# A change to a kernel

A Trainium2 kernel in raw Bass. Each change is traced through the code before it is run; then its result is given, and at the end why.

## The inputs

From the reference program:

~~~python
kernel_name = 'mk_xattn_ffn_d2_seqx_r8_f9e1e2'
~~~

The reference program's inputs, by name, type and shape:

~~~text
x: float32 [8, 128, 256]
ctx_2048: float32 [8, 128, 256]
L0_xattn_theta_w: float32 [64, 128]
L0_xattn_theta_b: float32 [64]
L0_xattn_phi_w: float32 [64, 128]
L0_xattn_phi_b: float32 [64]
L0_xattn_g_w: float32 [64, 128]
L0_xattn_g_b: float32 [64]
L0_xattn_ln_gamma: float32 [64, 256]
L0_xattn_ln_beta: float32 [64, 256]
L0_xattn_out_w: float32 [128, 64]
L0_xattn_out_b: float32 [128]
L0_ffn_w_gate: float32 [1024, 256]
L0_ffn_w_up: float32 [1024, 256]
L0_ffn_w_down: float32 [256, 1024]
L1_xattn_Wq: float32 [256, 256]
L1_xattn_bq: float32 [256]
L1_xattn_Wkv: float32 [256, 512]
L1_xattn_bkv: float32 [512]
L1_xattn_Wp: float32 [256, 256]
L1_xattn_bp: float32 [256]
L1_ffn_w1: float32 [1024, 256]
L1_ffn_b1: float32 [1024]
L1_ffn_gamma: float32 [1024]
L1_ffn_beta: float32 [1024]
L1_ffn_w2: float32 [256, 1024]
L1_ffn_b2: float32 [256]
~~~

## The kernel

This version passes the check below. Parts that the changes do not touch are left out, as marked.

~~~python
from contextlib import ExitStack
import numpy as np
import concourse.bass as bass
from concourse import mybir
ALU = mybir.AluOpType
ACT = mybir.ActivationFunctionType
AX = mybir.AxisListType
F32 = mybir.dt.float32
BF16 = mybir.dt.bfloat16
I16 = mybir.dt.int16
P = 128
T = 8
NP = T // 2
D = 256
F = 1024
FC = F // P
L = 64
H = 16
HD = D // H
NK = T * P
SLOT = 64
EPS = 1e-5
QMIN = 1e-8
LN255 = float(np.log(255.0))
TINY = 2.0 ** -100
U = T * H
RND_LAG = 2
MOVE_LAG = 3
DVE_MOVE_LAG = 4
TR_LAG = 5
AV_LAG = 7
O_LAG = 6
MOVE_EVERY = 5
GATE_BANKS = (4, 5, 0, 1)
UP_BANKS = (6, 7, 2, 3)
ROWS = ["bq", "bk", "bp", "b2"]
WIDE_ROWS = ["b1", "gamma", "beta"]
def by_dve(u):
    return u % MOVE_EVERY == 0
def moved_by_dve(u):
    return u // MOVE_EVERY + 1
def build(nc, x, ctx_in, att_w, out_w, gam_bet, cols, ident, hada, blk, rows, wide_rows, w_gate, w_up, w_down,
          wq, wkv, wp, w1, w2, out):
    with ExitStack() as stack:
        def sb(name, shape, dt=F32):
            return stack.enter_context(nc.sbuf_tensor(name, shape, dt))
        def sem(name):
            return stack.enter_context(nc.semaphore(name))
# ... lines 49 to 51 left out
        x1 = sb("x1", [P, T, D])
        xn = sb("xn", [P, T, D])
        x2, x3 = xc, xs
# ... lines 55 to 58 left out
        idf = sb("idf", [P, P])
# ... lines 60 to 63 left out
        mhalf = sb("mhalf", [P, T])
        row = sb("row", [P, len(ROWS) * D])
        rowv = {n: row[:, D * i:D * i + D] for i, n in enumerate(ROWS)}
        wqs = sb("wqs", [P, 2, D])
        wkvs = sb("wkvs", [P, 2, 2 * D])
        wps = sb("wps", [P, 2, D])
        stage = sb("stage", [P, 2, 2 * F])
# ... lines 71 to 73 left out
        wmean = sb("wmean", [P, 5])
        wrec = sb("wrec", [P, 5])
        st = sb("st", [P, T, 2, 6])
        mv = sb("mv", [P, 4, T, 2])
        ve = sb("ve", [P, 4, T])
        rstd = sb("rstd", [P, 4, T])
        small = sb("small", [P, 24, T])
        am, amr, sd, fac, ymx, ycl, yrc, yqs, ydq, nmr = (small[:, i, :] for i in range(10))
        ra = sb("ra", [P, 9 * 1024])
        thph = ra[:, 0:2048].rearrange("p (j n) -> p j n", j=NP)
        gsb = ra[:, 2048:2560].rearrange("p (b n) -> p b n", b=2)
        prob = ra[:, 2560:4608].rearrange("p (b n) -> p b n", b=2)
# ... lines 86 to 92 left out
        rb = sb("rb", [P, 12 * 1024])
# ... lines 94 to 109 left out
        qz = [rb[:, 1024 * b:1024 * b + 1024].bitcast(BF16).rearrange("p (j e n) -> p j e n", e=2, n=P) for b in range(2)]
        osb = rb[:, 2048:4096].rearrange("p (t n) -> p t n", t=T)
        oT = rb[:, 7168:7680].rearrange("p (b c n) -> p b c n", b=2, c=2)
        hA = [rb[:, 1024 * b:1024 * b + 1024] for b in range(2)]
        hB = [rb[:, 2048 + 1024 * b:3072 + 1024 * b] for b in range(2)]
        wide = rb[:, 4096:7168]
        rowv.update({n: wide[:, F * i:F * i + F] for i, n in enumerate(WIDE_ROWS)})
        hC = [rb[:, 8192 + 1024 * b:9216 + 1024 * b] for b in range(2)]
        xqi = sb("xqi", [P, 2, 2 * D], I16)
        xqb = sb("xqb", [P, 2, 2 * D], BF16)
        xqT = sb("xqT", [P, 2, NK], BF16)
# ... lines 121 to 124 left out
        yi = sB[:, :].bitcast(I16).rearrange("p (b n) -> p b n", b=2)
# ... lines 126 to 136 left out
        va = sb("va", [P, 3, 2])
# ... lines 138 to 141 left out
        ps = stack.enter_context(nc.psum_tensor("ps", [P, 8 * 512], F32))
        def bank(b, n=1):
            return ps[:, b * 512:(b + n) * 512]
        def bank16(b):
            return bank(b).bitcast(BF16)
        ld_x = [sem(f"ld_x{j}") for j in range(NP)]
        ld_c = [sem(f"ld_c{j}") for j in range(NP)]
        ld_att, ld_const, ld_row, ld_kvw, ld_qpw = (sem(n) for n in
                                                    ("ld_att", "ld_const", "ld_row", "ld_kvw", "ld_qpw"))
        ld_wide = sem("ld_wide")
# ... lines 152 to 169 left out
        xq_done, xq_tr, xq_tr_sb = sem("xq_done"), sem("xq_tr"), sem("xq_tr_sb")
# ... lines 171 to 180 left out
        s_ps, s_max, s_bias, s_exp, s_round, s_tr, s_tr_dve, s_tr_act, s_av = (
            sem(n) for n in ("s_ps", "s_max", "s_bias", "s_exp", "s_round", "s_tr", "s_tr_dve", "s_tr_act", "s_av"))
        o_norm, o_tr, o_tr_sb, p_ps, x3_done, x2b = (
            sem(n) for n in ("o_norm", "o_tr", "o_tr_sb", "p_ps", "x3_done", "x2b"))
        f_ps, f_h, f_gelu, f_st, f_rstd, f_norm, f_scale, f_int, f_bf, f_tr, f_tr_sb, f_dn, f_out, x3b = (
            sem(n) for n in ("f_ps", "f_h", "f_gelu", "f_st", "f_rstd", "f_norm", "f_scale", "f_int", "f_bf",
                             "f_tr", "f_tr_sb", "f_dn", "f_out", "x3b"))
        x_d = x.rearrange("b p d -> p b d")
        c_d = ctx_in.rearrange("b p d -> p b d")
        o_d = out.rearrange("b p d -> p b d")
        w_d = [w_gate, w_up, w_down, w1, w2]
        GATE, UP, DOWN, W1, W2 = range(5)
        def mixing(hf, level):
            src = (inter[:, hf, :, :], mixed, inter[:, hf, :, :])[level]
            dst = (mixed, inter[:, hf, :, :], mixes[hf])[level]
            split = dict(b=2, c=FC >> (level + 1))
            return tuple(v.rearrange("p (a b c) n -> p a b (c n)", **split) for v in (src, dst))
        def wslot(i):
            return stage[:, i % 2, :]
        def pair(buf, j):
            return buf[:, 2 * j:2 * j + 2, :]
        block = stack.enter_context(nc.Block())
        @block.sync
        def _(sp):
            sp.dma_start(attw[:, :], att_w).then_inc(ld_att, 16)
            for j in range(NP):
                sp.dma_start(pair(xs, j), pair(x_d, j)).then_inc(ld_x[j], 16)
                sp.dma_start(pair(cx, j), pair(c_d, j)).then_inc(ld_c[j], 16)
            sp.dma_start(wkvs[:, :, :], wkv).then_inc(ld_kvw, 16)
            for i in range(2):
                sp.dma_start(wslot(i), w_d[i]).then_inc(ld_w[i], 16)
            sp.dma_start(wqs[:, :, :], wq).then_inc(ld_qpw, 16)
            sp.dma_start(wps[:, :, :], wp).then_inc(ld_qpw, 16)
            for i in range(2, 5):
                sp.wait_ge(w_int, i - 1)
                sp.dma_start(wslot(i), w_d[i]).then_inc(ld_w[i], 16)
            sp.wait_ge(q_four, NP)
            sp.dma_start(wide, wide_rows.to_broadcast([P, wide.shape[1]])).then_inc(ld_wide, 16)
            sp.wait_ge(qz_zero, 1)
            for t in range(T):
                sp.wait_ge(q_tr_sb, t + 1)
                if t >= 2:
                    sp.wait_ge(s_ps, H * (t - 1))
                for e in range(2):
                    r = slice(SLOT * e, SLOT * e + SLOT)
                    sp.dma_start(qz[t % 2][r, :, e, :], qT[r, t, :, :]).then_inc(q_pad[t % 2], 16)
            for t in range(T):
                sp.wait_ge(f_out, t + 1)
                sp.dma_start(o_d[:, t, :], xn[:, t, :]).then_inc(out_done, 16)
            sp.wait_ge(out_done, 16 * T)
        @block.gpsimd
        def _(pool):
            link_n = [0]
            def link(ins):
                link_n[0] += 1
                ins.then_inc(pool_link, 1)
                pool.wait_ge(pool_link, link_n[0])
            def rsqrt(src, tmp, dst, n, done):
                link(nc.gpsimd.tensor_scalar(tmp, src, EPS, 1.0, ALU.add, ALU.mult))
                nc.gpsimd.tensor_tensor(dst, tmp, mhalf[:, 0:n], ALU.pow).then_inc(done, 1)
            def ln(stage_i, j):
                pool.wait_ge(ln_stats, NP * stage_i + j + 1)
                rsqrt(mv[:, stage_i, 2 * j:2 * j + 2, 1], ve[:, stage_i, 2 * j:2 * j + 2],
                      rstd[:, stage_i, 2 * j:2 * j + 2], 2, ln_rstd)
# ... lines 245 to 282 left out
            for j in range(NP):
                pool.wait_ge(x2_done, 2 * j + 2)
                pool.wait_ge(ld_row, 16)
                nc.gpsimd.tensor_tensor(pair(x1, j), pair(x2, j),
                                        rowv["bp"].unsqueeze(1).to_broadcast([P, 2, D]), ALU.add).then_inc(x2b, 1)
            pool.wait_ge(q_ps, NP)
            nc.gpsimd.memset(rb[:, 0:2048], 0.0).then_inc(qz_zero, 1)
            for u in range(T * H):
                t, h = divmod(u, H)
                pool.wait_ge(s_max, u + 1)
                nc.gpsimd.tensor_scalar(eb[:, u % 3:u % 3 + 1], nm[:, u % 3:u % 3 + 1], sq[:, t, h:h + 1],
                                        LN255, ALU.mult, ALU.add).then_inc(s_bias, 1)
            for j in range(NP):
                ln(3, j)
            for j in range(NP):
                pool.wait_ge(x3_done, 2 * j + 2)
                nc.gpsimd.tensor_tensor(pair(x1, j), pair(x3, j),
                                        rowv["b2"].unsqueeze(1).to_broadcast([P, 2, D]), ALU.add).then_inc(x3b, 1)
            for t in range(T):
                pool.wait_ge(f_st, t + 1)
                rsqrt(ydq[:, t:t + 1], ve[:, 0, t:t + 1], yqs[:, t:t + 1], 1, f_rstd)
        @block.scalar
        def _(act):
            A = nc.scalar.activation
            act.dma_start(idf[:, :], ident).then_inc(ld_const, 16)
            act.dma_start(col[:, :], cols).then_inc(ld_const, 16)
            act.dma_start(gb[:, :, :], gam_bet).then_inc(ld_const, 16)
# ... lines 310 to 314 left out
            def thph_out(j):
                act.wait_ge(a_thph, j + 1)
                b = bank(4 + j % 2)
                A(thph[:, j, 0:D], b[:, 0:D], ACT.Identity, bias=col[:, 0:1])
                A(thph[:, j, D:2 * D], b[:, D:2 * D], ACT.Identity, bias=col[:, 1:2]).then_inc(a_thph_sb, 1)
# ... lines 320 to 338 left out
            def w_sums(i):
                act.wait_ge(ld_w[i], 16)
                A(tern[:, i, :], wslot(i), ACT.Abs, accum_out=wsum[:, i:i + 1]).then_inc(w_abs, 1)
# ... lines 342 to 362 left out
            def ctxT_out(j):
                act.wait_ge(c_t, j + 1)
                A(ctxT[:, :, D * j:D * j + D], bank(j % 2).rearrange("p (c n) -> p c n", c=2),
                  ACT.Copy).then_inc(c_t_sb, 1)
# ... lines 367 to 379 left out
            def vT_out(c):
                act.wait_ge(v_ps, c + 1)
                A(vT[:, c, :], bank(6, 2), ACT.Identity, bias=col[:, 4 + c:5 + c]).then_inc(v_sb, 1)
# ... lines 383 to 393 left out
            def sB_out(j):
                act.wait_ge(sb_ps, j + 1)
                A(sB[:, D * j:D * j + D], bank(2 + j % 2)[:, 0:D], ACT.Identity,
                  scale=wmean[:, GATE:GATE + 1]).then_inc(sb_done, 1)
# ... lines 398 to 417 left out
            def n_out(j):
                act.wait_ge(n_tr, j + 1)
                A(xn3T[:, :, D * j:D * j + D], bank(j % 2).rearrange("p (c n) -> p c n", c=2),
                  ACT.Copy).then_inc(n_tr_sb, 1)
            def qT_out(t):
                act.wait_ge(q_tr, t + 1)
                A(qT[:, t, :, :], bank16(4 + t % 2).rearrange("p (j n) -> p j n", j=H // 2),
                  ACT.Copy).then_inc(q_tr_sb, 1)
# ... lines 426 to 432 left out
            def o_out(t):
                act.wait_ge(o_tr, t + 1)
                if t >= 2:
                    act.wait_ge(p_ps, t - 1)
                for c in range(2):
                    ins = A(oT[:, t % 2, c, :], bank(t % 2)[:, P * c:P * c + P], ACT.Identity, scale=va[:, 1, c:c + 1])
                ins.then_inc(o_tr_sb, 1)
            for u in range(U + MOVE_LAG):
                if u < U:
                    t, h = divmod(u, H)
# ... lines 443 to 447 left out
                    A(esc[u % 3], bank(2 * (u % 3), 2), ACT.Exp, bias=eb[:, u % 3:u % 3 + 1], scale=sq[:, t, h:h + 1],
                      accum_out=es[:, t % 2, h:h + 1]).then_inc(s_exp, 1)
                w = u - MOVE_LAG
                if 0 <= w < U and not by_dve(w):
                    act.wait_ge(s_tr, w + 1)
                    if w >= 3:
                        act.wait_ge(s_av, w - 2)
                    A(rT[w % 3].bitcast(F32), bank(6), ACT.Copy).then_inc(s_tr_act, 1)
            for t in range(T):
                o_out(t)
            def gelu(t):
                act.wait_ge(f_h, t + 1)
                if t >= 2:
                    act.wait_ge(f_norm, t - 1)
                A(hB[t % 2], hA[t % 2], ACT.Gelu).then_inc(f_gelu, 1)
            def f_round(t):
                act.wait_ge(f_scale, t + 1)
                if t >= 2:
                    act.wait_ge(f_bf, t - 1)
                A(yi[:, t % 2, :], hC[t % 2], ACT.Identity, scale=yrc[:, t:t + 1]).then_inc(f_int, 1)
            for t in range(T + 1):
                if t < T:
                    gelu(t)
                if t >= 1:
                    f_round(t - 1)
        @block.vector
        def _(dve):
            V = nc.vector
            link_n = [0]
            def link(ins):
                link_n[0] += 1
                ins.then_inc(dve_link, 1)
                dve.wait_ge(dve_link, link_n[0])
            def ln_statistics(stage_i, j, src):
                for t in (2 * j, 2 * j + 1):
                    ins = V.bn_stats(st[:, t, 0, :], src[:, t, :])
                link(ins)
                for t in (2 * j, 2 * j + 1):
                    ins = V.bn_aggr(mv[:, stage_i, t, :], st[:, t, 0, :])
                ins.then_inc(ln_stats, 1)
            def ln_apply(stage_i, j, src):
                dve.wait_ge(ln_rstd, NP * stage_i + j + 1)
                for t in (2 * j, 2 * j + 1):
                    ins = V.tensor_scalar(xn[:, t, :], src[:, t, :], mv[:, stage_i, t, 0:1],
                                          rstd[:, stage_i, t:t + 1], ALU.subtract, ALU.mult)
                ins.then_inc(ln_out, 1)
# ... lines 494 to 498 left out
            def a_maximum(j):
                dve.wait_ge(a_sc, j + 1)
                V.tensor_reduce(nmax[:, j % 2, :], bank(2 * (j % 2), 2).rearrange("p (i n) -> p i n", i=4), AX.X,
                                ALU.max, negate=True).then_inc(a_max, 1)
# ... lines 503 to 609 left out
            def v_out(c):
                dve.wait_ge(v_tr, c + 1)
                V.tensor_copy(vq[:, :, P * c:P * c + P],
                              bank16(6 + c).rearrange("p (t n) -> p t n", t=T)).then_inc(v_tr_sb, 1)
# ... lines 614 to 619 left out
            def w_scales(i):
                dve.wait_ge(w_tot, i + 1)
                link(V.tensor_scalar(wmean[:, i:i + 1], bank(7)[:, 256 + i:257 + i], 1.0 / (D * F), EPS, ALU.mult, ALU.max))
                V.reciprocal(wrec[:, i:i + 1], wmean[:, i:i + 1]).then_inc(w_scale, 1)
            def w_clip(i):
                dve.wait_ge(w_int, i + 1)
                V.tensor_scalar(tern[:, i, :], wint[:, :], 1.0, -1.0, ALU.min, ALU.max).then_inc(w_tern, 1)
# ... lines 627 to 629 left out
            def quantise_tokens(j, levels, n):
                dve.wait_ge(ln_out, NP * (1 if levels == 128.0 else 3) + j + 1)
                tj = slice(2 * j, 2 * j + 2)
                link(V.tensor_reduce(am[:, tj], pair(xn, j), AX.X, ALU.max, apply_absolute_value=True))
                link(V.tensor_scalar(am[:, tj], am[:, tj], EPS, None, ALU.max))
                link(V.reciprocal(amr[:, tj], am[:, tj]))
                if n >= 2:
                    dve.wait_ge(xq_tr, n - 1)
                for i in range(2):
                    t = 2 * j + i
                    ins = V.tensor_scalar(xqi[:, n % 2, D * i:D * i + D], xn[:, t, :], amr[:, t:t + 1], levels,
                                          ALU.mult, ALU.mult)
                link(ins)
                V.tensor_scalar(xqb[:, n % 2, :], xqi[:, n % 2, :], 127.0, None, ALU.min).then_inc(xq_done, 1)
            def xqT_out(j, n, b):
                dve.wait_ge(xq_tr, n + 1)
                V.tensor_copy(xqT[:, :, D * j:D * j + D], b.rearrange("p (c n) -> p c n", c=2)).then_inc(xq_tr_sb, 1)
            def token_scales(j):
                tj = slice(2 * j, 2 * j + 2)
# ... lines 649 to 717 left out
            def y_residual(t):
                dve.wait_ge(dn_ps, t + 1)
                V.scalar_tensor_tensor(out=x2[:, t, :], in0=bank(6 + t % 2)[:, 0:D], scalar=ydq[:, t:t + 1],
                                       in1=x1[:, t, :], op0=ALU.mult, op1=ALU.add).then_inc(x2_done, 1)
# ... lines 722 to 734 left out
            def q_quant4(j):
                dve.wait_ge(q_ps, j + 1)
                link(quantise_rows(bank(2 + j % 2).rearrange("p (b n) -> p b n", b=2), rowv["bq"], j, 0.25,
                                   sq[:, 2 * j:2 * j + 2, :].rearrange("p t h -> p (t h)"), ki))
                if j >= 2:
                    dve.wait_ge(q_tr, 2 * (j - 1))
                v = k3[j % 2].rearrange("p (a s d) -> p a s d", s=4, d=HD)
                kq = ki.rearrange("p (a d) -> p a d", d=HD)
                for s in range(4):
                    ins = V.tensor_scalar(v[:, :, s, :], kq, 127.0, -127.0, ALU.min, ALU.max)
                ins.then_inc(q_four, 1)
# ... lines 746 to 749 left out
                ln_apply(2, j, x2)
            for j in range(NP):
                q_quant4(j)
            def o_scale(t):
                dve.wait_ge(s_av, H * t + H)
                if t >= 1:
                    dve.wait_ge(o_norm, t)
                link(V.reciprocal(er[:, :], es[:, t % 2, :]))
                V.tensor_tensor(osb[:, t, :].rearrange("p (h d) -> p h d", h=H),
                                bank(7)[:, 0:D].rearrange("p (h d) -> p h d", h=H),
                                er[:, :].unsqueeze(2).to_broadcast([P, H, HD]), ALU.mult).then_inc(o_norm, 1)
            def o_residual(t):
                dve.wait_ge(p_ps, t + 1)
                dve.wait_ge(x2b, t // 2 + 1)
                V.tensor_tensor(x3[:, t, :], bank(2 + t % 2)[:, 0:D], x1[:, t, :], ALU.add).then_inc(x3_done, 1)
            for u in range(U + DVE_MOVE_LAG):
                if u < U:
                    dve.wait_ge(s_ps, u + 1)
# ... lines 768 to 778 left out
                if 0 <= w < U:
                    dve.wait_ge(s_exp, w + 1)
                    if w >= 3:
                        dve.wait_ge(s_tr, w - 2)
                    V.tensor_scalar(rq[w % 3], esc[w % 3], 255.0, TINY, ALU.min, ALU.max).then_inc(s_round, 1)
                if u >= H + O_LAG and (u - O_LAG) % H == 0:
                    o_scale((u - O_LAG) // H - 1)
            o_scale(T - 1)
            for t in range(T):
                o_residual(t)
            for j in range(NP):
                dve.wait_ge(x3_done, 2 * j + 2)
                ln_statistics(3, j, x3)
            for j in range(NP):
                ln_apply(3, j, x3)
                quantise_tokens(j, 127.0, NP + j)
                tj = slice(2 * j, 2 * j + 2)
                link(V.tensor_scalar(sd[:, tj], am[:, tj], wmean[:, W1:W1 + 1], 1.0 / 127.0, ALU.mult, ALU.mult))
                if j >= 1:
                    xqT_out(j - 1, NP + j - 1, bank16(6 + (j - 1) % 2)[:, 0:512])
            xqT_out(NP - 1, 2 * NP - 1, bank16(6 + (NP - 1) % 2)[:, 0:512])
            dve.wait_ge(ld_wide, 16)
            def f_bias(t):
                dve.wait_ge(f_ps, t + 1)
                if t >= 2:
                    dve.wait_ge(f_gelu, t - 1)
                V.scalar_tensor_tensor(out=hA[t % 2], in0=bank(2 + 2 * (t % 2), 2), scalar=sd[:, t:t + 1],
                                       in1=rowv["b1"], op0=ALU.mult, op1=ALU.add).then_inc(f_h, 1)
            def f_stats(t):
                dve.wait_ge(f_gelu, t + 1)
                V.bn_stats(st[:, t, 0, :], hB[t % 2][:, 0:512])
                link(V.bn_stats(st[:, t, 1, :], hB[t % 2][:, 512:1024]))
                link(V.bn_aggr(mv[:, 0, t, :], st[:, t, :, :].rearrange("p a b -> p (a b)")))
                V.tensor_copy(ydq[:, t:t + 1], mv[:, 0, t, 1:2]).then_inc(f_st, 1)
            def f_affine(t):
                if t >= 2:
                    dve.wait_ge(f_int, t - 1)
                link(V.scalar_tensor_tensor(out=hC[t % 2], in0=hB[t % 2], scalar=mv[:, 0, t, 0:1],
                                            in1=rowv["gamma"], op0=ALU.subtract, op1=ALU.mult))
                dve.wait_ge(f_rstd, t + 1)
                link(V.scalar_tensor_tensor(out=hC[t % 2], in0=hC[t % 2], scalar=yqs[:, t:t + 1],
                                            in1=rowv["beta"], op0=ALU.mult, op1=ALU.add))
                c = slice(t, t + 1)
                V.tensor_reduce(ymx[:, c], hC[t % 2], AX.X, ALU.max, apply_absolute_value=True).then_inc(f_norm, 1)
                dve.wait_ge(f_norm, t + 1)
                link(V.tensor_scalar(ycl[:, c], ymx[:, c], EPS, None, ALU.max))
                V.tensor_scalar(fac[:, c], ycl[:, c], wmean[:, W2:W2 + 1], 1.0 / 127.0, ALU.mult, ALU.mult)
                link(V.reciprocal(nmr[:, c], ycl[:, c]))
                V.tensor_scalar(yrc[:, c], nmr[:, c], 127.0, None, ALU.mult).then_inc(f_scale, 1)
            def f_to_bf(t):
                dve.wait_ge(f_int, t + 1)
                if t >= 2:
                    dve.wait_ge(f_tr, t - 1)
                V.tensor_scalar(yb[:, t % 2, :], yi[:, t % 2, :], 127.0, None, ALU.min).then_inc(f_bf, 1)
            def fT_out(t):
                dve.wait_ge(f_tr, t + 1)
                if t >= 2:
                    dve.wait_ge(f_dn, t - 1)
                V.tensor_copy(yT[:, t % 2, :], bank16(t % 2)).then_inc(f_tr_sb, 1)
            def f_residual(t):
                dve.wait_ge(f_dn, t + 1)
                dve.wait_ge(x3b, t // 2 + 1)
                V.scalar_tensor_tensor(out=xn[:, t, :], in0=bank(6 + t % 2)[:, 0:D],
                                       scalar=fac[:, t:t + 1], in1=x1[:, t, :], op0=ALU.mult,
                                       op1=ALU.add).then_inc(f_out, 1)
            for t in range(T + 2):
                if t < T:
                    f_bias(t)
                if 1 <= t <= T:
                    f_affine(t - 1)
                if t < T:
                    f_stats(t)
                if 1 <= t <= T:
                    f_to_bf(t - 1)
                    fT_out(t - 1)
                if t >= 2:
                    f_residual(t - 2)
        @block.tensor
        def _(pe):
            M = nc.tensor.matmul
            TR = nc.tensor.transpose
# ... lines 860 to 1021 left out
            def w_total(i):
                pe.wait_ge(w_abs, i + 1)
                pe.wait_ge(const_set, 1)
                M(bank(7)[:, 256 + i:257 + i], ones[:, :], wsum[:, i:i + 1], start=True, stop=True).then_inc(w_tot, 1)
            pe.wait_ge(v_tr_sb, 2)
            for i in range(3):
                w_total(i)
            def token_transposes(j, n, b):
                pe.wait_ge(xq_done, n + 1)
                if j >= 2:
                    pe.wait_ge(xq_tr_sb, n - 1)
                for c in range(2):
                    for i in range(2):
                        ins = TR(b[:, D * c + P * i:D * c + P * i + P], xqb[:, n % 2, D * i + P * c:D * i + P * c + P],
                                 idb[:, :])
                ins.then_inc(xq_tr, 1)
            def gate_scale(j):
                pe.wait_ge(d_diag, j + 1)
                if j >= 2:
                    pe.wait_ge(sb_done, j - 1)
                for i in range(2):
                    ins = M(bank(2 + j % 2)[:, P * i:P * i + P], ones[:, :], diag[:, i, :], start=True, stop=True)
                ins.then_inc(sb_ps, 1)
# ... lines 1045 to 1069 left out
            def wide_transposes(t, ready, freed, b, done):
                pe.wait_ge(ready, t + 1)
                if t >= 2:
                    pe.wait_ge(freed, t - 1)
                for c in range(FC):
                    ins = TR(b[:, P * c:P * c + P], yb[:, t % 2, P * c:P * c + P], idb[:, :])
                ins.then_inc(done, 1)
            def down(t, w, ready, freed, b, done):
                pe.wait_ge(ready, t + 1)
                if t >= 2:
                    pe.wait_ge(freed, t - 1)
                for c in range(FC):
                    ins = M(b, yT[:, t % 2, P * c:P * c + P], tern[:, w, D * c:D * c + D], start=(c == 0),
                            stop=(c == FC - 1))
                ins.then_inc(done, 1)
# ... lines 1085 to 1141 left out
            def scores(u):
                t, h = divmod(u, H)
                if h == 0:
                    pe.wait_ge(q_pad[t % 2], 32 * (t // 2 + 1))
                if u >= 3:
                    pe.wait_ge(s_exp, u - 2)
                for hf in range(2):
                    ins = M(bank(2 * (u % 3) + hf), qz[t % 2][:, h // 2, h % 2, :], kT[:, h // 2, 512 * hf:512 * hf + 512],
                            start=True, stop=True)
                ins.then_inc(s_ps, 1)
            def moved(u):
                if by_dve(u):
                    pe.wait_ge(s_tr_dve, moved_by_dve(u))
                else:
                    pe.wait_ge(s_tr_act, u + 1 - moved_by_dve(u))
            def round_transposes(u):
                pe.wait_ge(s_round, u + 1)
                if u >= 1:
                    moved(u - 1)
                for c in range(T):
                    ins = TR(bank16(6)[:, P * c:P * c + P], rq[u % 3][:, P * c:P * c + P], idb[:, :])
                ins.then_inc(s_tr, 1)
            def attend(u):
                t, h = divmod(u, H)
                moved(u)
                if h == 0 and t >= 1:
                    pe.wait_ge(o_norm, t)
                for c in range(T):
                    ins = M(bank(7)[:, HD * h:HD * h + HD], rT[u % 3][:, P * c:P * c + P],
                            vq[:, c, HD * h:HD * h + HD], start=(c == 0), stop=(c == T - 1))
                ins.then_inc(s_av, 1)
            def o_transposes(t):
                pe.wait_ge(o_norm, t + 1)
                if t >= 2:
                    pe.wait_ge(o_tr_sb, t - 1)
                for c in range(2):
                    ins = TR(bank(t % 2)[:, P * c:P * c + P], osb[:, t, P * c:P * c + P], idf[:, :])
                ins.then_inc(o_tr, 1)
            def o_project(t):
                pe.wait_ge(o_tr_sb, t + 1)
                if t >= 2:
                    pe.wait_ge(x3_done, t - 1)
                for k in range(2):
                    ins = M(bank(2 + t % 2)[:, 0:D], oT[:, t % 2, k, :], wps[:, k, :], start=(k == 0), stop=(k == 1))
                ins.then_inc(p_ps, 1)
            pe.wait_ge(q_four, NP)
            pe.wait_ge(q_tr_sb, T)
            pe.wait_ge(x2_done, T)
            for u in range(U + AV_LAG):
                if u < U:
                    scores(u)
                if 0 <= u - TR_LAG < U:
                    round_transposes(u - TR_LAG)
                if 0 <= u - AV_LAG < U:
                    attend(u - AV_LAG)
            pe.wait_ge(s_exp, U)
            for t in range(T + 1):
                if t < T:
                    o_transposes(t)
                if t >= 1:
                    o_project(t - 1)
            def widen(t):
                pe.wait_ge(xq_tr_sb, NP + t // 2 + 1)
                if t >= 2:
                    pe.wait_ge(f_h, t - 1)
                for hf in range(2):
                    for k in range(2):
                        ins = M(bank(2 + 2 * (t % 2) + hf), xqT[:, k, P * t:P * t + P],
                                tern[:, W1, F * k + 512 * hf:F * k + 512 * hf + 512], start=(k == 0), stop=(k == 1))
                ins.then_inc(f_ps, 1)
            pe.wait_ge(x3_done, T)
            pe.wait_ge(w_tern, 5)
            for j in range(NP):
                token_transposes(j, NP + j, bank16(6 + j % 2)[:, 0:512])
            for t in range(T + 1):
                if t < T:
                    widen(t)
                if t >= 1:
                    wide_transposes(t - 1, f_bf, f_tr_sb, bank16((t - 1) % 2), f_tr)
                    if t == 1:
                        pe.wait_ge(xq_tr_sb, 2 * NP)
                    down(t - 1, W2, f_tr_sb, f_out, bank(6 + (t - 1) % 2)[:, 0:D], f_dn)
def kernel(**inputs):
    import concourse.bacc as bacc
    from concourse.bass_utils import run_bass_kernel_spmd
    a = {k: np.ascontiguousarray(v) for k, v in inputs.items()}
    f32 = np.float32
    def chunks(w, n):
        return np.ascontiguousarray(w.reshape(n, P, -1).transpose(1, 0, 2))
    def twice(v):
        return np.concatenate([v, v], axis=0)
    had = np.array([[1.0]], f32)
    for _ in range(7):
        had = np.block([[had, had], [had, -had]]).astype(f32)
    bv = a["L1_xattn_bkv"][D:]
    row_of = {"bq": "L1_xattn_bq", "bp": "L1_xattn_bp", "b2": "L1_ffn_b2", "b1": "L1_ffn_b1",
              "gamma": "L1_ffn_gamma", "beta": "L1_ffn_beta"}
    arrays = {
        "x": a["x"], "ctx_in": a["ctx_2048"],
        "att_w": np.concatenate([a["L0_xattn_theta_w"].T, a["L0_xattn_phi_w"].T, a["L0_xattn_g_w"].T], axis=1),
        "out_w": twice(a["L0_xattn_out_w"].T),
        "gam_bet": np.stack([twice(a["L0_xattn_ln_gamma"]), twice(a["L0_xattn_ln_beta"])], axis=1),
        "cols": np.stack([twice(a["L0_xattn_theta_b"]), twice(a["L0_xattn_phi_b"]), twice(a["L0_xattn_g_b"]),
                          a["L0_xattn_out_b"], bv[:P], bv[P:]], axis=1),
        "ident": np.eye(P, dtype=f32),
        "hada": had,
        "blk": np.kron(np.eye(2), np.full((L, L), 1.0 / L)).astype(f32),
        "rows": np.concatenate([a["L1_xattn_bkv"][:D] if n == "bk" else a[row_of[n]] for n in ROWS])[None, :],
        "wide_rows": np.concatenate([a[row_of[n]] for n in WIDE_ROWS])[None, :],
        "w_gate": chunks(a["L0_ffn_w_gate"].T, 2).reshape(P, -1),
        "w_up": chunks(a["L0_ffn_w_up"].T, 2).reshape(P, -1),
        "w_down": chunks(a["L0_ffn_w_down"].T, FC).reshape(P, -1),
        "wq": chunks(a["L1_xattn_Wq"], 2), "wkv": chunks(a["L1_xattn_Wkv"], 2), "wp": chunks(a["L1_xattn_Wp"], 2),
        "w1": chunks(a["L1_ffn_w1"].T, 2).reshape(P, -1),
        "w2": chunks(a["L1_ffn_w2"].T, FC).reshape(P, -1),
    }
    arrays = {k: np.ascontiguousarray(v) for k, v in arrays.items()}
    nc = bacc.Bacc("TRN2", target_bir_lowering=False, num_devices=1)
    args = [nc.dram_tensor(k, v.shape, mybir.dt.from_np(v.dtype), kind="ExternalInput").ap() for k, v in arrays.items()]
    out = nc.dram_tensor("out", (T, P, D), F32, kind="ExternalOutput").ap()
    build(nc, *args, out)
    r = run_bass_kernel_spmd(nc, [arrays], core_ids=[0])
    return r.results[0]["out"]
~~~

## The check

Each version is built for the chip and then run in the instruction-level simulator with its race detector on. The run must end, and the outputs must be finite and agree with the reference within bounds. A version can fail by a data race, a semaphore race, a deadlock, NaN or inf, wrong values, a read of memory that it has not written, or a refusal by the build. The simulator fills memory that was never written with NaN and refuses most reads of bytes that still belong to an earlier tile.

## Change 1, to the kernel above

~~~diff
--- before.py
+++ after.py
@@ -30,11 +30,16 @@
 TR_LAG = 5
 AV_LAG = 7
 O_LAG = 6
+PROJ_LAG = 9
+TOKEN_BANKS = (0, 1, 6, 7)
 MOVE_EVERY = 5
 GATE_BANKS = (4, 5, 0, 1)
 UP_BANKS = (6, 7, 2, 3)
 ROWS = ["bq", "bk", "bp", "b2"]
 WIDE_ROWS = ["b1", "gamma", "beta"]
+def projected_at(u):
+    t, r = divmod(u - PROJ_LAG, H)
+    return t - 1 if r == 0 and 1 <= t < T else None
 def by_dve(u):
     return u % MOVE_EVERY == 0
 def moved_by_dve(u):
@@ -79,6 +84,7 @@
         rstd = sb("rstd", [P, 4, T])
         small = sb("small", [P, 24, T])
         am, amr, sd, fac, ymx, ycl, yrc, yqs, ydq, nmr = (small[:, i, :] for i in range(10))
+        fsum, fneg, fsq, fvar, frs, fnrs = (small[:, i, :] for i in range(10, 16))
         ra = sb("ra", [P, 9 * 1024])
         thph = ra[:, 0:2048].rearrange("p (j n) -> p j n", j=NP)
         gsb = ra[:, 2048:2560].rearrange("p (b n) -> p b n", b=2)
@@ -110,11 +116,11 @@
         qz = [rb[:, 1024 * b:1024 * b + 1024].bitcast(BF16).rearrange("p (j e n) -> p j e n", e=2, n=P) for b in range(2)]
         osb = rb[:, 2048:4096].rearrange("p (t n) -> p t n", t=T)
         oT = rb[:, 7168:7680].rearrange("p (b c n) -> p b c n", b=2, c=2)
-        hA = [rb[:, 1024 * b:1024 * b + 1024] for b in range(2)]
-        hB = [rb[:, 2048 + 1024 * b:3072 + 1024 * b] for b in range(2)]
         wide = rb[:, 4096:7168]
         rowv.update({n: wide[:, F * i:F * i + F] for i, n in enumerate(WIDE_ROWS)})
-        hC = [rb[:, 8192 + 1024 * b:9216 + 1024 * b] for b in range(2)]
+        hw = [ra[:, F * t:F * t + F] for t in range(T)]
+        squares = rb[:, 0:512].bitcast(BF16)
+        xq4 = stage[:, 0, 0:F].bitcast(BF16).rearrange("p (j n) -> p j n", j=NP)
         xqi = sb("xqi", [P, 2, 2 * D], I16)
         xqb = sb("xqb", [P, 2, 2 * D], BF16)
         xqT = sb("xqT", [P, 2, NK], BF16)
@@ -182,14 +188,17 @@
             sem(n) for n in ("s_ps", "s_max", "s_bias", "s_exp", "s_round", "s_tr", "s_tr_dve", "s_tr_act", "s_av"))
         o_norm, o_tr, o_tr_sb, p_ps, x3_done, x2b = (
             sem(n) for n in ("o_norm", "o_tr", "o_tr_sb", "p_ps", "x3_done", "x2b"))
-        f_ps, f_h, f_gelu, f_st, f_rstd, f_norm, f_scale, f_int, f_bf, f_tr, f_tr_sb, f_dn, f_out, x3b = (
-            sem(n) for n in ("f_ps", "f_h", "f_gelu", "f_st", "f_rstd", "f_norm", "f_scale", "f_int", "f_bf",
-                             "f_tr", "f_tr_sb", "f_dn", "f_out", "x3b"))
+        f_ps, f_h, f_gelu, f_mean, f_sq, f_rstd, f_norm, f_gamma, f_scale, f_int, f_bf, f_tr, f_tr_sb, f_dn, f_out, x3b = (
+            sem(n) for n in ("f_ps", "f_h", "f_gelu", "f_mean", "f_sq", "f_rstd", "f_norm", "f_gamma", "f_scale",
+                             "f_int", "f_bf", "f_tr", "f_tr_sb", "f_dn", "f_out", "x3b"))
+        wp_set = sem("wp_set")
         x_d = x.rearrange("b p d -> p b d")
         c_d = ctx_in.rearrange("b p d -> p b d")
         o_d = out.rearrange("b p d -> p b d")
         w_d = [w_gate, w_up, w_down, w1, w2]
         GATE, UP, DOWN, W1, W2 = range(5)
+        def tokens(n):
+            return xqb[:, n % 2, :] if n < NP else xq4[:, n - NP, :]
         def mixing(hf, level):
             src = (inter[:, hf, :, :], mixed, inter[:, hf, :, :])[level]
             dst = (mixed, inter[:, hf, :, :], mixes[hf])[level]
@@ -287,20 +296,41 @@
                                         rowv["bp"].unsqueeze(1).to_broadcast([P, 2, D]), ALU.add).then_inc(x2b, 1)
             pool.wait_ge(q_ps, NP)
             nc.gpsimd.memset(rb[:, 0:2048], 0.0).then_inc(qz_zero, 1)
-            for u in range(T * H):
+            def x3_b2(t):
+                pool.wait_ge(x3_done, t + 1)
+                nc.gpsimd.tensor_tensor(x1[:, t, :], x3[:, t, :], rowv["b2"], ALU.add).then_inc(x3b, 1)
+            for u in range(U):
                 t, h = divmod(u, H)
                 pool.wait_ge(s_max, u + 1)
                 nc.gpsimd.tensor_scalar(eb[:, u % 3:u % 3 + 1], nm[:, u % 3:u % 3 + 1], sq[:, t, h:h + 1],
                                         LN255, ALU.mult, ALU.add).then_inc(s_bias, 1)
-            for j in range(NP):
-                ln(3, j)
-            for j in range(NP):
-                pool.wait_ge(x3_done, 2 * j + 2)
-                nc.gpsimd.tensor_tensor(pair(x1, j), pair(x3, j),
-                                        rowv["b2"].unsqueeze(1).to_broadcast([P, 2, D]), ALU.add).then_inc(x3b, 1)
-            for t in range(T):
-                pool.wait_ge(f_st, t + 1)
-                rsqrt(ydq[:, t:t + 1], ve[:, 0, t:t + 1], yqs[:, t:t + 1], 1, f_rstd)
+                if projected_at(u - 1) is not None:
+                    x3_b2(projected_at(u - 1))
+                tl = projected_at(u - 2)
+                if tl is not None and tl % 2 == 1:
+                    ln(3, tl // 2)
+            x3_b2(T - 1)
+            ln(3, NP - 1)
+            def f_minus_mean(t):
+                pool.wait_ge(f_gelu, t + 1)
+                nc.gpsimd.tensor_scalar(fneg[:, t:t + 1], fsum[:, t:t + 1], -1.0 / F, None, ALU.mult).then_inc(f_mean, 1)
+            def f_gammas(t):
+                pool.wait_ge(f_norm, t + 1)
+                pool.wait_ge(ld_wide, 16)
+                nc.gpsimd.tensor_tensor(hw[t], hw[t], rowv["gamma"], ALU.mult).then_inc(f_gamma, 1)
+            def f_rstds(t):
+                pool.wait_ge(f_sq, t + 1)
+                c = slice(t, t + 1)
+                link(nc.gpsimd.tensor_scalar(fvar[:, c], fsq[:, c], 1.0 / F, EPS, ALU.mult, ALU.add))
+                link(nc.gpsimd.tensor_tensor(frs[:, c], fvar[:, c], mhalf[:, 0:1], ALU.pow))
+                nc.gpsimd.tensor_tensor(fnrs[:, c], frs[:, c], fneg[:, c], ALU.mult).then_inc(f_rstd, 1)
+            for t in range(T + 1):
+                if t < T:
+                    f_minus_mean(t)
+                if t >= 1:
+                    f_gammas(t - 1)
+                if t < T:
+                    f_rstds(t)
         @block.scalar
         def _(act):
             A = nc.scalar.activation
@@ -434,9 +464,8 @@
                 act.wait_ge(o_tr, t + 1)
                 if t >= 2:
                     act.wait_ge(p_ps, t - 1)
-                for c in range(2):
-                    ins = A(oT[:, t % 2, c, :], bank(t % 2)[:, P * c:P * c + P], ACT.Identity, scale=va[:, 1, c:c + 1])
-                ins.then_inc(o_tr_sb, 1)
+                A(oT[:, t % 2, :, :], bank(7 if t == T - 1 else 6)[:, 0:D].rearrange("p (c n) -> p c n", c=2),
+                  ACT.Copy).then_inc(o_tr_sb, 1)
             for u in range(U + MOVE_LAG):
                 if u < U:
                     t, h = divmod(u, H)
@@ -453,23 +482,36 @@
                     if w >= 3:
                         act.wait_ge(s_av, w - 2)
                     A(rT[w % 3].bitcast(F32), bank(6), ACT.Copy).then_inc(s_tr_act, 1)
-            for t in range(T):
-                o_out(t)
+                tp = projected_at(w + TR_LAG)
+                if tp is not None:
+                    o_out(tp)
             def gelu(t):
                 act.wait_ge(f_h, t + 1)
-                if t >= 2:
-                    act.wait_ge(f_norm, t - 1)
-                A(hB[t % 2], hA[t % 2], ACT.Gelu).then_inc(f_gelu, 1)
+                A(hw[t], hw[t], ACT.Gelu, accum_out=fsum[:, t:t + 1]).then_inc(f_gelu, 1)
+            def f_squares(t):
+                act.wait_ge(f_mean, t + 1)
+                if t >= 1:
+                    act.wait_ge(f_sq, t)
+                A(squares, hw[t], ACT.Square, bias=fneg[:, t:t + 1], accum_out=fsq[:, t:t + 1]).then_inc(f_sq, 1)
+            def f_normalise(t):
+                act.wait_ge(f_rstd, t + 1)
+                A(hw[t], hw[t], ACT.Identity, bias=fnrs[:, t:t + 1], scale=frs[:, t:t + 1]).then_inc(f_norm, 1)
             def f_round(t):
                 act.wait_ge(f_scale, t + 1)
                 if t >= 2:
                     act.wait_ge(f_bf, t - 1)
-                A(yi[:, t % 2, :], hC[t % 2], ACT.Identity, scale=yrc[:, t:t + 1]).then_inc(f_int, 1)
-            for t in range(T + 1):
+                A(yi[:, t % 2, :], hw[t], ACT.Identity, scale=yrc[:, t:t + 1]).then_inc(f_int, 1)
+            for t in range(T + 3):
+                if t == 1:
+                    o_out(T - 1)
                 if t < T:
                     gelu(t)
-                if t >= 1:
-                    f_round(t - 1)
+                if t >= 3:
+                    f_round(t - 3)
+                if 1 <= t <= T:
+                    f_normalise(t - 1)
+                if t < T:
+                    f_squares(t)
         @block.vector
         def _(dve):
             V = nc.vector
@@ -633,14 +675,16 @@
                 link(V.tensor_reduce(am[:, tj], pair(xn, j), AX.X, ALU.max, apply_absolute_value=True))
                 link(V.tensor_scalar(am[:, tj], am[:, tj], EPS, None, ALU.max))
                 link(V.reciprocal(amr[:, tj], am[:, tj]))
+                if 2 <= n < NP:
+                    dve.wait_ge(xq_tr, n - 1)
                 if n >= 2:
-                    dve.wait_ge(xq_tr, n - 1)
+                    dve.wait_ge(xq_done, n - 1)
                 for i in range(2):
                     t = 2 * j + i
                     ins = V.tensor_scalar(xqi[:, n % 2, D * i:D * i + D], xn[:, t, :], amr[:, t:t + 1], levels,
                                           ALU.mult, ALU.mult)
                 link(ins)
-                V.tensor_scalar(xqb[:, n % 2, :], xqi[:, n % 2, :], 127.0, None, ALU.min).then_inc(xq_done, 1)
+                V.tensor_scalar(tokens(n), xqi[:, n % 2, :], 127.0, None, ALU.min).then_inc(xq_done, 1)
             def xqT_out(j, n, b):
                 dve.wait_ge(xq_tr, n + 1)
                 V.tensor_copy(xqT[:, :, D * j:D * j + D], b.rearrange("p (c n) -> p c n", c=2)).then_inc(xq_tr_sb, 1)
@@ -750,6 +794,10 @@
                 ln_apply(2, j, x2)
             for j in range(NP):
                 q_quant4(j)
+            dve.wait_ge(ld_qpw, 32)
+            for k in range(2):
+                ins = V.tensor_scalar(wps[:, k, :], wps[:, k, :], va[:, 1, k:k + 1], None, ALU.mult)
+            ins.then_inc(wp_set, 1)
             def o_scale(t):
                 dve.wait_ge(s_av, H * t + H)
                 if t >= 1:
@@ -761,7 +809,12 @@
             def o_residual(t):
                 dve.wait_ge(p_ps, t + 1)
                 dve.wait_ge(x2b, t // 2 + 1)
-                V.tensor_tensor(x3[:, t, :], bank(2 + t % 2)[:, 0:D], x1[:, t, :], ALU.add).then_inc(x3_done, 1)
+                V.tensor_tensor(x3[:, t, :], bank(7 if t == T - 1 else 6)[:, 0:D], x1[:, t, :],
+                                ALU.add).then_inc(x3_done, 1)
+            def f_tokens(j):
+                quantise_tokens(j, 127.0, NP + j)
+                tj = slice(2 * j, 2 * j + 2)
+                link(V.tensor_scalar(sd[:, tj], am[:, tj], wmean[:, W1:W1 + 1], 1.0 / 127.0, ALU.mult, ALU.mult))
             for u in range(U + DVE_MOVE_LAG):
                 if u < U:
                     dve.wait_ge(s_ps, u + 1)
@@ -783,47 +836,34 @@
                     V.tensor_scalar(rq[w % 3], esc[w % 3], 255.0, TINY, ALU.min, ALU.max).then_inc(s_round, 1)
                 if u >= H + O_LAG and (u - O_LAG) % H == 0:
                     o_scale((u - O_LAG) // H - 1)
+                if projected_at(u) is not None:
+                    o_residual(projected_at(u))
+                tl = projected_at(u - 1)
+                if tl is not None and tl % 2 == 1:
+                    dve.wait_ge(x3_done, tl + 1)
+                    ln_statistics(3, tl // 2, x3)
+                tl = projected_at(u - 3)
+                if tl is not None and tl % 2 == 1:
+                    ln_apply(3, tl // 2, x3)
+                tl = projected_at(u - 5)
+                if tl is not None and tl % 2 == 1:
+                    f_tokens(tl // 2)
             o_scale(T - 1)
-            for t in range(T):
-                o_residual(t)
-            for j in range(NP):
-                dve.wait_ge(x3_done, 2 * j + 2)
-                ln_statistics(3, j, x3)
-            for j in range(NP):
-                ln_apply(3, j, x3)
-                quantise_tokens(j, 127.0, NP + j)
-                tj = slice(2 * j, 2 * j + 2)
-                link(V.tensor_scalar(sd[:, tj], am[:, tj], wmean[:, W1:W1 + 1], 1.0 / 127.0, ALU.mult, ALU.mult))
-                if j >= 1:
-                    xqT_out(j - 1, NP + j - 1, bank16(6 + (j - 1) % 2)[:, 0:512])
-            xqT_out(NP - 1, 2 * NP - 1, bank16(6 + (NP - 1) % 2)[:, 0:512])
+            for j in range(NP - 1):
+                xqT_out(j, NP + j, bank16(TOKEN_BANKS[j])[:, 0:512])
             dve.wait_ge(ld_wide, 16)
             def f_bias(t):
                 dve.wait_ge(f_ps, t + 1)
-                if t >= 2:
-                    dve.wait_ge(f_gelu, t - 1)
-                V.scalar_tensor_tensor(out=hA[t % 2], in0=bank(2 + 2 * (t % 2), 2), scalar=sd[:, t:t + 1],
+                V.scalar_tensor_tensor(out=hw[t], in0=bank(2 + 2 * (t % 2), 2), scalar=sd[:, t:t + 1],
                                        in1=rowv["b1"], op0=ALU.mult, op1=ALU.add).then_inc(f_h, 1)
-            def f_stats(t):
-                dve.wait_ge(f_gelu, t + 1)
-                V.bn_stats(st[:, t, 0, :], hB[t % 2][:, 0:512])
-                link(V.bn_stats(st[:, t, 1, :], hB[t % 2][:, 512:1024]))
-                link(V.bn_aggr(mv[:, 0, t, :], st[:, t, :, :].rearrange("p a b -> p (a b)")))
-                V.tensor_copy(ydq[:, t:t + 1], mv[:, 0, t, 1:2]).then_inc(f_st, 1)
-            def f_affine(t):
-                if t >= 2:
-                    dve.wait_ge(f_int, t - 1)
-                link(V.scalar_tensor_tensor(out=hC[t % 2], in0=hB[t % 2], scalar=mv[:, 0, t, 0:1],
-                                            in1=rowv["gamma"], op0=ALU.subtract, op1=ALU.mult))
-                dve.wait_ge(f_rstd, t + 1)
-                link(V.scalar_tensor_tensor(out=hC[t % 2], in0=hC[t % 2], scalar=yqs[:, t:t + 1],
-                                            in1=rowv["beta"], op0=ALU.mult, op1=ALU.add))
+            def f_scales(t):
+                dve.wait_ge(f_gamma, t + 1)
+                link(V.tensor_tensor(hw[t], hw[t], rowv["beta"], ALU.add))
                 c = slice(t, t + 1)
-                V.tensor_reduce(ymx[:, c], hC[t % 2], AX.X, ALU.max, apply_absolute_value=True).then_inc(f_norm, 1)
-                dve.wait_ge(f_norm, t + 1)
+                link(V.tensor_reduce(ymx[:, c], hw[t], AX.X, ALU.max, apply_absolute_value=True))
                 link(V.tensor_scalar(ycl[:, c], ymx[:, c], EPS, None, ALU.max))
+                link(V.reciprocal(nmr[:, c], ycl[:, c]))
                 V.tensor_scalar(fac[:, c], ycl[:, c], wmean[:, W2:W2 + 1], 1.0 / 127.0, ALU.mult, ALU.mult)
-                link(V.reciprocal(nmr[:, c], ycl[:, c]))
                 V.tensor_scalar(yrc[:, c], nmr[:, c], 127.0, None, ALU.mult).then_inc(f_scale, 1)
             def f_to_bf(t):
                 dve.wait_ge(f_int, t + 1)
@@ -837,22 +877,30 @@
                 V.tensor_copy(yT[:, t % 2, :], bank16(t % 2)).then_inc(f_tr_sb, 1)
             def f_residual(t):
                 dve.wait_ge(f_dn, t + 1)
-                dve.wait_ge(x3b, t // 2 + 1)
+                dve.wait_ge(x3b, t + 1)
                 V.scalar_tensor_tensor(out=xn[:, t, :], in0=bank(6 + t % 2)[:, 0:D],
                                        scalar=fac[:, t:t + 1], in1=x1[:, t, :], op0=ALU.mult,
                                        op1=ALU.add).then_inc(f_out, 1)
-            for t in range(T + 2):
+            for t in range(T + 5):
                 if t < T:
                     f_bias(t)
-                if 1 <= t <= T:
-                    f_affine(t - 1)
-                if t < T:
-                    f_stats(t)
-                if 1 <= t <= T:
-                    f_to_bf(t - 1)
-                    fT_out(t - 1)
-                if t >= 2:
-                    f_residual(t - 2)
+                if t == 0:
+                    o_residual(T - 1)
+                    dve.wait_ge(x3_done, T)
+                    ln_statistics(3, NP - 1, x3)
+                if t == 1:
+                    ln_apply(3, NP - 1, x3)
+                    f_tokens(NP - 1)
+                if t == 3:
+                    xqT_out(NP - 1, 2 * NP - 1, bank16(TOKEN_BANKS[NP - 1])[:, 0:512])
+                if 2 <= t < T + 2:
+                    f_scales(t - 2)
+                if 3 <= t < T + 3:
+                    f_to_bf(t - 3)
+                if 4 <= t < T + 4:
+                    fT_out(t - 4)
+                if t >= 5:
+                    f_residual(t - 5)
         @block.tensor
         def _(pe):
             M = nc.tensor.matmul
@@ -1028,11 +1076,11 @@
                 w_total(i)
             def token_transposes(j, n, b):
                 pe.wait_ge(xq_done, n + 1)
-                if j >= 2:
+                if 2 <= n < NP:
                     pe.wait_ge(xq_tr_sb, n - 1)
                 for c in range(2):
                     for i in range(2):
-                        ins = TR(b[:, D * c + P * i:D * c + P * i + P], xqb[:, n % 2, D * i + P * c:D * i + P * c + P],
+                        ins = TR(b[:, D * c + P * i:D * c + P * i + P], tokens(n)[:, D * i + P * c:D * i + P * c + P],
                                  idb[:, :])
                 ins.then_inc(xq_tr, 1)
             def gate_scale(j):
@@ -1156,7 +1204,11 @@
                     pe.wait_ge(s_tr_act, u + 1 - moved_by_dve(u))
             def round_transposes(u):
                 pe.wait_ge(s_round, u + 1)
-                if u >= 1:
+                if projected_at(u + TR_LAG - 1) is not None:
+                    pe.wait_ge(o_tr_sb, projected_at(u + TR_LAG - 1) + 1)
+                elif projected_at(u + TR_LAG - 2) is not None:
+                    pe.wait_ge(x3_done, projected_at(u + TR_LAG - 2) + 1)
+                elif u >= 1:
                     moved(u - 1)
                 for c in range(T):
                     ins = TR(bank16(6)[:, P * c:P * c + P], rq[u % 3][:, P * c:P * c + P], idb[:, :])
@@ -1172,21 +1224,19 @@
                 ins.then_inc(s_av, 1)
             def o_transposes(t):
                 pe.wait_ge(o_norm, t + 1)
-                if t >= 2:
-                    pe.wait_ge(o_tr_sb, t - 1)
                 for c in range(2):
-                    ins = TR(bank(t % 2)[:, P * c:P * c + P], osb[:, t, P * c:P * c + P], idf[:, :])
+                    ins = TR(bank(7 if t == T - 1 else 6)[:, P * c:P * c + P], osb[:, t, P * c:P * c + P], idf[:, :])
                 ins.then_inc(o_tr, 1)
             def o_project(t):
                 pe.wait_ge(o_tr_sb, t + 1)
-                if t >= 2:
-                    pe.wait_ge(x3_done, t - 1)
                 for k in range(2):
-                    ins = M(bank(2 + t % 2)[:, 0:D], oT[:, t % 2, k, :], wps[:, k, :], start=(k == 0), stop=(k == 1))
+                    ins = M(bank(7 if t == T - 1 else 6)[:, 0:D], oT[:, t % 2, k, :], wps[:, k, :], start=(k == 0),
+                            stop=(k == 1))
                 ins.then_inc(p_ps, 1)
             pe.wait_ge(q_four, NP)
             pe.wait_ge(q_tr_sb, T)
             pe.wait_ge(x2_done, T)
+            pe.wait_ge(wp_set, 1)
             for u in range(U + AV_LAG):
                 if u < U:
                     scores(u)
@@ -1194,12 +1244,12 @@
                     round_transposes(u - TR_LAG)
                 if 0 <= u - AV_LAG < U:
                     attend(u - AV_LAG)
-            pe.wait_ge(s_exp, U)
-            for t in range(T + 1):
-                if t < T:
-                    o_transposes(t)
-                if t >= 1:
-                    o_project(t - 1)
+                if projected_at(u) is not None:
+                    moved(u - TR_LAG)
+                    o_transposes(projected_at(u))
+                if projected_at(u - 1) is not None:
+                    moved(u - TR_LAG)
+                    o_project(projected_at(u - 1))
             def widen(t):
                 pe.wait_ge(xq_tr_sb, NP + t // 2 + 1)
                 if t >= 2:
@@ -1209,18 +1259,25 @@
                         ins = M(bank(2 + 2 * (t % 2) + hf), xqT[:, k, P * t:P * t + P],
                                 tern[:, W1, F * k + 512 * hf:F * k + 512 * hf + 512], start=(k == 0), stop=(k == 1))
                 ins.then_inc(f_ps, 1)
-            pe.wait_ge(x3_done, T)
+            pe.wait_ge(s_exp, U)
             pe.wait_ge(w_tern, 5)
-            for j in range(NP):
-                token_transposes(j, NP + j, bank16(6 + j % 2)[:, 0:512])
-            for t in range(T + 1):
+            for j in range(NP - 1):
+                token_transposes(j, NP + j, bank16(TOKEN_BANKS[j])[:, 0:512])
+            for t in range(T + 4):
                 if t < T:
                     widen(t)
-                if t >= 1:
-                    wide_transposes(t - 1, f_bf, f_tr_sb, bank16((t - 1) % 2), f_tr)
-                    if t == 1:
-                        pe.wait_ge(xq_tr_sb, 2 * NP)
-                    down(t - 1, W2, f_tr_sb, f_out, bank(6 + (t - 1) % 2)[:, 0:D], f_dn)
+                if t == 0:
+                    o_transposes(T - 1)
+                    o_project(T - 1)
+                if t == 3:
+                    token_transposes(NP - 1, 2 * NP - 1, bank16(TOKEN_BANKS[NP - 1])[:, 0:512])
+                    pe.wait_ge(xq_tr_sb, NP + 2)
+                if 3 <= t < T + 3:
+                    wide_transposes(t - 3, f_bf, f_tr_sb, bank16((t - 3) % 2), f_tr)
+                if t == 4:
+                    pe.wait_ge(xq_tr_sb, 2 * NP)
+                if t >= 4:
+                    down(t - 4, W2, f_tr_sb, f_out, bank(6 + t % 2)[:, 0:D], f_dn)
 def kernel(**inputs):
     import concourse.bacc as bacc
     from concourse.bass_utils import run_bass_kernel_spmd
~~~

### Trace

**Step 1. The diff in order.**
- Constants: PROJ_LAG = 9, TOKEN_BANKS = (0, 1, 6, 7), and `projected_at`.
- `small` rows 10 to 15 become fsum to fnrs.
- hA, hB, hC go. `hw[t]` lies in ra[0:8192], `squares` in rb[0:512], `xq4` in stage slot 0.
- Semaphores: f_st goes; f_mean, f_sq, f_gamma and wp_set arrive. `tokens(n)` chooses xqb or xq4.
- Pool: x3_b2 and ln(3, ..) move into the score loop. A tail has x3_b2(7), ln(3, 3), then f_minus_mean, f_gammas, f_rstds.
- ScalarE: o_out reads bank 6 (bank 7 for t = 7), moves into the loop, and o_out(7) goes into the tail. f_squares and f_normalise are new.
- VectorE: an xq_done wait, wps scaled in place, residual, statistics and tokens moved into the loop, and a new tail.
- PE: token banks, bank 6 waits, projection in the loop, a new tail with o_transposes(7) and o_project(7).

**Step 2. projected_at.** `divmod(u - 9, 16)` with remainder 0 and 1 <= t < 8 gives u = 25, 41, ..., 121 and returns 0, 1, ..., 6. The value 7 is never returned, so token tile 7 must be handled in the tails.

**Step 3. Bank 6, first trip.** PE at u = 25 issues scores(25), round_transposes(20), attend(18), `moved(20)`, then o_transposes(0) into bank 6. At u = 26, round_transposes(21) waits `o_tr_sb` >= 1, then `moved(21)` comes before o_project(0). At u = 27, round_transposes(22) waits `x3_done` >= 1. Each reuse of bank 6 is closed by its own wait: the last projection, at 121 and 122, is freed at round_transposes(118) by x3_done >= 7.

**Step 4. Does the loop hang?** ScalarE reaches o_out(0) in its iteration 23, after exp(23). PE needs s_exp >= 23 for scores(25) and s_exp >= 24 for scores(26), both already given. moved(20) comes from VectorE iteration 24, which needs s_ps 25 and s_tr 21; PE 24 and 25 give them. VectorE iteration 25 blocks in o_residual(0) on p_ps >= 1. PE 26 needs moved(21) from ScalarE iteration 24, whose bias depends on s_max 25 from VectorE iteration 24. That chain is satisfied.

**Step 5. A middle trip with a VectorE move.** u = 89 projects tile 4, and unit 85 is moved by VectorE. The move sits in VectorE iteration 89 by DVE_MOVE_LAG = 4 (its lines are partly left out). It needs s_tr 86, and PE 90 issues round_transposes(85) after o_tr_sb >= 5, from ScalarE iteration 87. No cycle shows.

**Step 6. Pool in the loop.** x3_b2(0) comes at Pool u = 26, after bias 26, and waits x3_done 1, given by VectorE iteration 25. ln(3, 0) comes at Pool u = 43 on ln_stats 13, from VectorE iteration 42. ln_apply comes at VectorE 44. These are satisfied in order.

**Step 7. xq4 and xqi.** xq4 needs 4 x 512 bf16 = 4096 bytes, which is 1024 fp32 of slot 0. That slot last held w_d[4]. w_clip(4) waits `w_int` 5, but its call site is left out, so the overwrite cannot be checked completely. xqi reuse is covered by `dve.wait_ge(xq_done, n - 1)`.

**Step 8. wps.** Can scaling wps replace scaling oT? oT[:, k, :] has the contraction dimension on partitions, as wps[:, k, :] does, so multiplying either by va[:, 1, k] gives the same product. ld_qpw reaches 32 with both loads, and PE waits wp_set. The writer of va is left out.

**Step 9. New buffers and tail banks.** squares lies on qz[0]; all scores precede widen on PE, and f_ps, f_h and f_gelu lead to the first write. What else ra holds is partly left out. Banks 0 to 5 are freed by s_exp >= 128, and bank 6 by attend(127)'s move. The fp32 outputs and [P, 1] operands are ordinary.

**Step 10. Start of the tail, engine by engine.** ScalarE's loop gives o_out(0) to o_out(6), so o_tr_sb stands at 7. Its tail at t = 0:
- `if t == 1: o_out(T - 1)` is skipped.
- gelu(0) waits f_h 1.
- f_round and f_normalise are skipped.
- `if t < T: f_squares(t)` runs f_squares(0), which waits `act.wait_ge(f_mean, t + 1)`, f_mean >= 1.

f_h 1 is available: PE issues widen(0) after xq_tr_sb 5, and VectorE runs f_bias(0) first at t = 0. ScalarE then stands at f_mean.

**Step 11. Who gives f_mean?** Only Pool's f_minus_mean(0). Before it, Pool's program has `x3_b2(T - 1)` with `pool.wait_ge(x3_done, t + 1)`, x3_done >= 8, and then `ln(3, NP - 1)`, which waits ln_stats 16. Pool stands at x3_done, which is 7.

**Step 12. Who gives x3_done 8?** VectorE at tail t = 0 runs o_residual(7), which waits p_ps >= 8. PE at tail t = 0 runs o_transposes(7), fed by o_norm 8 from o_scale(7), then o_project(7), which waits `o_tr_sb` >= 8. The eighth increment of o_tr_sb is o_out(7) on ScalarE, placed at t == 1, behind f_squares(0).

**Step 13. Is there another way round?** Could o_out(7) run from the score loop? Step 2 shows that 7 is never returned; w + TR_LAG ends at 132 and the next hit would be 137. f_mean, x3_done, p_ps and o_tr_sb have no other printed increments. Each engine's program passes its own waits in order, and ScalarE's queue is strict FIFO. The cycle is closed: ScalarE f_squares(0) -> f_mean from Pool -> x3_done 8 from VectorE -> p_ps 8 from PE -> o_tr_sb 8 from ScalarE behind f_squares(0). It depends on no timing.

**Step 14. The rest of the tail, briefly.** f_gammas(t) waits f_norm, and f_normalise(t) follows f_rstd(t). Pool issues f_rstds(t) in the trip before f_gammas(t), so that order fits. Bank 7 for token tile 3 comes after x3 tile 7 through xq_done 8. No further fault shows there.

**Step 15. Forecast.** The certain finding is the four-engine cycle at the start of the feed-forward tail. It holds on every schedule, because the semaphore values stand at 7, 7 and 7 where 8 is needed. The open points, xq4's old contents and the other tenants of ra, lie in left-out lines and show no fault. The kernel is expected to stop with ScalarE waiting for f_mean.

Verdict before the run: it deadlocks (chance of passing: 3 in 100).

### Result

The version deadlocked.

~~~text
DeadlockException: Deadlock detected!
simulate(): machine quiescent with 31 timeline(s) still parked — deadlock:
  core 0 I-106: parked on SemWait { wait: SyncWait { sync_type: semaphore, id: 226, ant_name: Some("f_out"), wait_mode: sem_ge_imm, wait_value: Some(1), wait_reg: None }, receive_overhead_ns: 0 }
  core 0 I-1582: parked on SemWait { wait: SyncWait { sync_type: semaphore, id: 215, ant_name: Some("f_mean"), wait_mode: sem_ge_imm, wait_value: Some(1), wait_reg: None }, receive_overhead_ns: 8 }
  core 0 I-3400: parked on SemWait { wait: SyncWait { sync_type: semaphore, id: 209, ant_name: Some("p_ps"), wait_mode: sem_ge_imm, wait_value: Some(8), wait_reg: None }, receive_overhead_ns: 11 }
  core 0 I-545: parked on SemWait { wait: SyncWait { sync_type: semaphore, id: 210, ant_name: Some("x3_done"), wait_mode: sem_ge_imm, wait_value: Some(8), wait_reg: None }, receive_overhead_ns: 35 }
[cut]
~~~

## Trying a fix

Steps 10 to 13 found this cycle. The printed message shows ScalarE at f_mean >= 1, Pool at x3_done >= 8 and VectorE at p_ps >= 8; its end is cut before PE's wait for o_tr_sb. `o_out(T - 1)` must precede `f_squares(0)`: the change's `t == 1` is one trip late.

~~~diff
--- before.py
+++ after.py
@@ -503,5 +503,5 @@
                 A(yi[:, t % 2, :], hw[t], ACT.Identity, scale=yrc[:, t:t + 1]).then_inc(f_int, 1)
             for t in range(T + 3):
-                if t == 1:
+                if t == 0:
                     o_out(T - 1)
                 if t < T:
~~~

o_out(7) needs only o_tr 8 and p_ps 6. PE reaches o_transposes(7) through widen(0) and o_scale(7), without any ScalarE tail step. Then o_tr_sb, p_ps and x3_done reach 8, ln_stats reaches 16, and Pool gives f_mean. The later tail trips close when counted. The risk is a hidden race or wrong values in the parts not yet run: the old tenants of ra and stage lie in left-out lines, so a pass is likely but not certain. Chance of passing: 83 in 100.

The patched version passed the check.

The pass confirms that `o_out(T - 1)` in trip 0 removes the wait cycle and that the rest of the tail ends with values within bounds; the patched version was not run on a chip. The patch cures the fault. It gives up `gelu(0)` ahead of `o_out(T - 1)`: ScalarE now waits for o_tr 8 first. By the code, a call between `gelu(0)` and `f_squares(0)` would also do.

## Why change 1 failed

The deciding rule is this: each engine passes its own waits in program order, so an increment placed behind a wait cannot help to satisfy it. No timing opens the cycle, so a chip would hang as well (not run). In the first kernel every `o_out(t)` preceded the first gelu, and f_mean did not exist.

The trace in hindsight. The forecast was right. Steps 10 to 13 decided it, and they hold but for one clause of step 13: 137 is no hit, since there t = 8 fails `t < T` and `projected_at` returns None. Steps 5, 7, 8 and 9 touch left-out lines and say so. The pass of the patched version leaves the doubts about xq4's old contents and the other tenants of ra without a fault in the simulator; it settles nothing about the chip.

To carry over. When a pipeline's last item is moved out of the loop into several engines' tails, list each engine's waits in program order for each tail trip and check that no engine waits for a result that depends on an increment placed later in its own program.
